# A change to a kernel

A Trainium2 kernel in raw Bass. Each change is traced through the code before it is run; then its result is given, and at the end why.

## The inputs

The reference program's inputs, by name, type and shape:

~~~text
x: float32 [128, 64, 128]
ctx_1024: float32 [128, 64, 128]
mask_BxS2_bf0: bool [128, 64]
L0_xattn_Wq: float32 [128, 1024]
L0_xattn_Wk: float32 [128, 1024]
L0_xattn_Wv: float32 [128, 1024]
L0_xattn_Wo: float32 [1024, 128]
L0_xattn_bo: float32 [128]
L0_ffn_ln_g: float32 [128]
L0_ffn_ln_b: float32 [128]
L0_ffn_rW: float32 [128, 8]
L0_ffn_rb: float32 [8]
L0_ffn_W1: float32 [8, 128, 256]
L0_ffn_b1: float32 [8, 256]
L0_ffn_W2: float32 [8, 256, 128]
L0_ffn_b2: float32 [8, 128]
~~~

## The kernel

This version passes the check below. Parts that the changes do not touch are left out, as marked.

~~~python
from contextlib import ExitStack
import concourse.bass as bass
from concourse import mybir
F32 = mybir.dt.float32
F32R = mybir.dt.float32r
BF16 = mybir.dt.bfloat16
U8 = mybir.dt.uint8
I32 = mybir.dt.int32
ALU = mybir.AluOpType
ACT = mybir.ActivationFunctionType
AX_X = mybir.AxisListType.X
P = 128
LN_EPS = 1e-5
NEG = -3.3895313892515355e38
TILE = 256
PAD_TOKEN = 20000.0
RING = 5
def pair_units(i):
    t, v, k = [f"T{i}{a}" for a in range(2)], [f"V{i}{a}" for a in range(4)], [f"K{i}{a}" for a in range(4)]
    if i % 2 == 0:
        rz, rl = (["RZ"], ["RL"]) if i == 2 else ([], [])
        return [f"P{i}", t[0], v[0], k[0], t[1]] + rz + [v[1], k[1], v[2], k[2]] + rl + [v[3], k[3]]
    rx = ["RX"] if i == 3 else []
    return [t[0], v[0], k[0], t[1]] + rx + [v[1], k[1], v[2], k[2], k[3], v[3]]
ORDER = [name for i in range(4) for name in pair_units(i)]
ORDER_START = ["P2"] + [f"K{i}{a}" for i in (2, 3) for a in range(4)]
ORDER_FIRST = [name for name in ORDER if name[0] != "R" and name not in ("T00", "T01")]
ORDER_LAST = [name for name in ORDER if name not in ORDER_START]
ORDER_TAIL = ["T00", "T01", "RZ", "RL", "RX"]
assert len(ORDER) % RING == 0 and ORDER[-RING:] == ORDER_FIRST[-RING:] and len(ORDER_FIRST) % RING == 0
def unit_owner(name):
    if name[0] == "K":
        return (0, 1) if name[2] == "0" else (1, 0)
    if name[0] == "V":
        return (2, 0)
    if name[0] == "P":
        return (2, 1)
    return {"T": (1, 0), "RZ": (1, 0), "RL": (0, 1), "RX": (0, 1)}[name if name[0] == "R" else "T"]
def total(order, who=None):
    return len(order) if who is None else sum(unit_owner(name)[who] for name in order)
class Group:
    def __init__(self, order, previous, base):
        self.order, self.previous, self.base = order, previous, base
        self.phase = 0 if previous is None else (
            len(ORDER_START) + len(ORDER_FIRST) + (len(ORDER_LAST) if order is ORDER_TAIL else 0)) % RING
    def count(self, who, n):
        return self.base(who) + total(self.order[:n], who)
    def done(self, name, who=None):
        return self.count(who, self.order.index(name) + 1)
    def freed(self, name):
        n = self.order.index(name) - RING
        if n < 0 and self.previous is None:
            return None
        before = self.order[n] if n >= 0 else self.previous[n]
        who = 1 if unit_owner(before)[1] else 0
        if n >= 0:
            return who, self.count(who, n + 1)
        return who, self.base(who) - (total(self.previous[n + 1:], who) if n < -1 else 0)
    def bank(self, name):
        return (self.phase + self.order.index(name)) % RING
def xattn_ffn_kernel(nc, x, ctx_in, mask, Wq, Wk, Wv, Wo, bo, ln_g, ln_b, rW, rb, W1, b1, W2, b2, out):
    B, S, D = x.shape
    INNER = Wq.shape[1]
    DH = 64
    H = INNER // DH
    E, _, HF = W1.shape
    FC = HF // P
    NP = B * S // P
    GP = 4
    NG = NP // GP
    TG = GP * P
    NTOK = B * S
    REGION = NTOK + TILE
    NB_MAX = NTOK // TILE
    NT = 2 * NTOK // TILE + E
    assert S == 64 and D == P and H == 16 and E == 8 and FC == 2 and NG == 16 and NT % 8 == 0
    x_t = x.rearrange("(n two) s d -> (two s) n d", two=2)
    c_t = ctx_in.rearrange("(n two) s d -> (two s) n d", two=2)
    out_t = out.rearrange("(n two) s d -> (two s) n d", two=2)
    CONSTS = 9 + 2 * E + 3 + 7
    TAB_NEXT, TAB_ALL = 1, 19
    with ExitStack() as es:
        def sb(name, shape, dt=F32):
            return es.enter_context(nc.sbuf_tensor(name, shape, dt))
        def sem(name):
            return es.enter_context(nc.semaphore(name))
        xs = sb("xs", [P, NP, D])
        c_in = sb("c_in", [P, GP, D])
        z = sb("z", [P, GP, D])
        SUB = 2 * P
        zT = [sb(f"zT{i}", [P, SUB]) for i in range(2)]
        cTh = [sb(f"cTh{i}", [P, SUB], F32R) for i in range(2)]
        cTl = [sb(f"cTl{i}", [P, SUB], F32R) for i in range(2)]
        Ah = sb("Ah", [P, H, D], F32R)
        Al = sb("Al", [P, H, D], F32R)
        Nh = sb("Nh", [P, 2, H // 2, D], F32R)
        Nl = sb("Nl", [P, 2, H // 2, D], F32R)
        kf = sb("kf", [P, H, TG])
        kfs = [kf[:, 8 * i:8 * i + 8, :].rearrange("p h t -> p (h t)").rearrange("p (h t) -> p h t", t=2 * P)
               for i in range(2)]
        vf = [sb(f"vf{i}", [P, 2, H // 2, D]) for i in range(2)]
        pr = [sb(f"pr{i}", [P, H, S]) for i in range(2)]
        pT = sb("pT", [P, H // 2, P])
        mask_b = sb("mask_b", [P, NP, S], BF16)
        B1, B2 = FC * D, FC * D + FC
        experts = sb("experts", [P, E, 2 * HF + B2 + D])
        upper_b = sb("upper_b", [P, P], BF16)
        ones_b = sb("ones_b", [P, P], BF16)
        b2_parts = sb("b2_parts", [3, E, D], BF16)
        not_first = sb("not_first", [3, 2])
        ident = sb("ident", [P, P])
        ident_b = sb("ident_b", [P, P], BF16)
        causal = sb("causal", [P, P])
        causal_q = sb("causal_q", [P, S])
        sel2 = sb("sel2", [2, P], BF16)
        bo_b = sb("bo_b", [P, D])
        rb_b = sb("rb_b", [P, E])
        rW_s = sb("rW_s", [P, E])
        vec_rows = sb("vec_rows", [E * FC + 2, P])
        vec_cols = sb("vec_cols", [P, E * FC + 2])
        b1c = vec_cols[:, 0:E * FC]
        gc = vec_cols[:, E * FC:E * FC + 1]
        bc = vec_cols[:, E * FC + 1:E * FC + 2]
        bc_wide = sb("bc_wide", [P, P])
        b1_sum = sb("b1_sum", [P, E * FC])
        rW_g = sb("rW_g", [P, E])
        rb_sum = sb("rb_sum", [P, E])
        rank = sb("rank", [P, E])
        region = sb("region", [P, E])
        half = sb("half", [P, GP])
        mx = sb("mx", [P, 2, H])
        sm = sb("sm", [P, 2, H])
        ri = sb("ri", [P, 2, H])
        norm = [dict(st=sb(f"st{i}", [P, GP, 6]), mv=sb(f"mv{i}", [P, GP, 2]), ve=sb(f"ve{i}", [P, GP]),
                     rs=sb(f"rs{i}", [P, GP])) for i in range(3)]
        xp = sb("xp", [P, GP, D])
        zrow = sb("zrow", [P, GP, D + 2])
# ... lines 138 to 154 left out
        mask_raw = es.enter_context(nc.sbuf_tensor("mask_raw", [2, NP, S], U8))
# ... lines 156 to 161 left out
        def part(*shape):
            n = 1
            for d in shape:
                n *= d
            cols = flat[:, cursor[0]:cursor[0] + n]
            cursor[0] += n
            assert cursor[0] <= H * TG
            if len(shape) == 1:
                return cols
            names = "abc"[:len(shape)]
            return cols.rearrange(f"p ({' '.join(names)}) -> p {' '.join(names)}",
                                  **dict(zip(names[1:], shape[1:])))
        TJ = TILE // P
# ... lines 175 to 179 left out
        DEEP = 4
        zin = [part(TJ, D + 2) for _ in range(DEEP)]
        w_f = [part(B2) for _ in range(DEEP)]
        y_sb = [part(TJ, D) for _ in range(DEEP)]
# ... lines 184 to 199 left out
        slots = nc.dram_tensor("slots", [REGION * E + TILE, D + 2], F32, kind="Internal").ap()
        mixed = nc.dram_tensor("mixed", [2 * B * S + DEEP * TILE, D], F32, kind="Internal").ap()
        bank = [es.enter_context(nc.psum_tensor(f"bank{i}", [P, 512], F32)) for i in range(8)]
        ring = bank[0:RING]
# ... lines 204 to 210 left out
        mrow_ok, mk_ps, mk_ok, cq_ok, vec_ps, vec_ok, w1_ok = (
            sem(n) for n in ("mrow_ok", "mk_ps", "mk_ok", "cq_ok", "vec_ps", "vec_ok", "w1_ok"))
        unit = sem("unit")
        act_ev = sem("act_ev")
        dve_ev = sem("dve_ev")
        sc_ps = sem("sc_ps")
# ... lines 217 to 243 left out
        out_s = [sem(f"out_s{i}") for i in range(DEEP)]
# ... lines 245 to 253 left out
        def aligned_loop(engine, first, end):
            return nc.Fori(first, end, engines=[engine], head_slot={engine: 0})
        ROUTE = 23
        FIN = GP + 1
        def after_first(who):
            return total(ORDER_START, who) + total(ORDER_FIRST, who)
        start = Group(ORDER_START, None, lambda who: 0)
        tail = Group(ORDER_TAIL, ORDER_LAST,
                     lambda who: after_first(who) + total(ORDER, who) * (NG - 2) + total(ORDER_LAST, who))
        def group_of(g, first=False, last=False):
            if first:
                return Group(ORDER_FIRST, ORDER_START, lambda who: total(ORDER_START, who))
            return Group(ORDER_LAST if last else ORDER, ORDER,
                         lambda who: after_first(who) + total(ORDER, who) * (g - 1))
        @block.sync
        def _(sp):
# ... lines 270 to 283 left out
            sp.dma_start(xs[:, GP:2 * GP, :], x_t[:, GP:2 * GP, :]).then_inc(ld_x, 16)
            def load_next(gr, g, last=False):
                sp.wait_ge(unit, gr.done("P0"))
                sp.dma_start(c_in[:, :, :], c_t[:, bass.ds(g * GP + GP, GP), :]).then_inc(ld_c, 16)
                if not last:
                    sp.wait_ge(st_ok, 9 * g + 18)
                    sp.dma_start(xs[:, bass.ds(g * GP + 2 * GP, GP), :],
                                 x_t[:, bass.ds(g * GP + 2 * GP, GP), :]).then_inc(ld_x, 16)
# ... lines 292 to 304 left out
            sp.wait_ge(tab, TAB_ALL)
            def load_tile(s, buf):
                row = sp.value_load(tile_row_i[0:1, bass.ds(s, 1)], min_val=0, max_val=REGION * E)
                sp.dma_start(zin[buf], slots[bass.ds(row, TILE), :].rearrange("(p j) c -> p j c", p=P)).then_inc(
                    zi[buf], 16)
            for s in range(DEEP):
# ... lines 311 to 317 left out
            for buf in range(DEEP):
                sp.wait_ge(out_s[buf], 16 * TJ * (NT // DEEP))
            def load_y(g, buf):
                sp.dma_start(y_in[buf], mixed[bass.ds(g * 2 * TG, 2 * TG), :].rearrange(
                    "(p k t) d -> p k t d", p=P, k=2)).then_inc(yl[buf], 16)
            for g in range(4):
                load_y(g, g)
# ... lines 325 to 335 left out
        def _(pool):
            pool.memset(ident[:, :], 0.0).then_inc(consts, 1)
            pool.memset(ident_b[:, :], 0.0).then_inc(consts, 1)
            pool.memset(causal[:, :], 0.0).then_inc(consts, 1)
            pool.memset(sel2[:, :], 1.0).then_inc(consts, 1)
# ... lines 341 to 369 left out
            def before_scatter():
                pool.tensor_tensor(idle_p[:, :], half[:, 0:1], half[:, 0:1], ALU.mult).then_inc(idle_ok, 1)
            def normalize(m, ready, n, src, dst, mid, dev, done):
                pool.wait_ge(ready, 9 * n + 9)
                pool.tensor_tensor(m["rs"][:, :], m["ve"][:, :], half[:, :], ALU.pow).then_inc(dev, 1)
                pool.tensor_tensor(dst, src, m["mv"][:, :, 0].unsqueeze(2).to_broadcast([P, GP, D]),
                                   ALU.subtract).then_inc(mid, 1)
                pool.wait_ge(mid, n + 1)
                pool.wait_ge(dev, n + 1)
                pool.tensor_tensor(dst, dst, m["rs"][:, :].unsqueeze(2).to_broadcast([P, GP, D]),
                                   ALU.mult).then_inc(done, GP)
            def prep(g, transposed=None):
                if transposed is not None:
                    pool.wait_ge(unit, transposed)
                normalize(norm[0], st_ok, g, xs[:, bass.ds(g * GP, GP), :], z[:, :, :], zc_ok, rs_ok, z_ok)
                pool.tensor_tensor(xs[:, bass.ds(g * GP, GP), :], xs[:, bass.ds(g * GP, GP), :],
                                   bo_b[:, :].unsqueeze(1).to_broadcast([P, GP, D]), ALU.add).then_inc(bo_ok, 1)
            def x1_norm(r, first=False):
                if not first:
                    pool.wait_ge(base_ok, r)
                    pool.wait_ge(s2_ok, 9 * r)
                normalize(norm[1], s1_ok, r, xs[:, bass.ds(r * GP, GP), :], xp[:, :, :], xc_ok, r1_ok, xp_ok)
            def z2_norm(r, rows=zrow, first=False):
                if not first:
                    pool.wait_ge(sent, 32 * GP * r)
                normalize(norm[2], s2_ok, r, xp[:, :, :], rows[:, :, 0:D], nc_ok, r2_ok, zn_ok)
                pool.tensor_tensor(xs[:, bass.ds(r * GP, GP), :], xs[:, bass.ds(r * GP, GP), :], xp[:, :, :],
                                   ALU.add).then_inc(base_ok, 1)
            def next_tokens(r):
                pool.wait_ge(sent, 32 * GP * r)
                pool.tensor_tensor(zrow[:, :, D], zrow[:, :, D], group_step[:, :], ALU.add).then_inc(tok_ok, 1)
                pool.wait_ge(tok_ok, r)
            def send_rows(rows, ix, first, end):
                for q in range(first, end):
                    k, t = q // GP, q % GP
                    pool.indirect_dma_start(
                        out=slots, out_offset=bass.IndirectOffsetOnAxis(ap=ix[:, k, t:t + 1], axis=0),
                        in_=rows[:, t, :], in_offset=None).then_inc(sent, 16)
            def send(r, rows=zrow, ix=slot_ix, upto=2 * GP):
                if not (isinstance(r, int) and r == 0):
                    pool.wait_ge(idle_ok, r)
                pool.wait_ge(zn_ok, GP * r + GP)
                pool.wait_ge(ix_ok, r + 1)
                before_scatter()
                send_rows(rows, ix, 0, upto)
# ... lines 415 to 431 left out
            send(NG - 3)
            x1_norm(NG - 2)
            z2_norm(NG - 2)
            next_tokens(NG - 2)
            send(NG - 2, upto=4)
            pool.wait_ge(unit, group_of(NG - 1, last=True).done("T31"))
            pool.iota(zlast[:, :, D], pattern=[[1, GP]], base=2 * TG * (NG - 1), channel_multiplier=2 * GP,
                      allow_small_or_imprecise_dtypes=True).then_inc(tok_ok, 1)
            x1_norm(NG - 1)
            send_rows(zrow, slot_ix, 4, 5)
            z2_norm(NG - 1, zlast, first=True)
            send_rows(zrow, slot_ix, 5, 2 * GP)
            pool.wait_ge(att_ps, 2 * NP)
            pool.iota(tile_no, pattern=[[1, NT]], base=0, channel_multiplier=0,
                      allow_small_or_imprecise_dtypes=True).then_inc(tn_ok, 1)
            pool.wait_ge(tok_ok, NG - 1)
            send(NG - 1, zlast, slot_ix_last)
            for s in range(NT):
                buf = s % DEEP
                pool.wait_ge(yi_ok, s + 1)
                pool.wait_ge(yv_ok, s + 1)
                for j in range(TJ):
                    pool.indirect_dma_start(
                        out=mixed, out_offset=bass.IndirectOffsetOnAxis(ap=ix_i[buf][:, j:j + 1], axis=0),
                        in_=y_sb[buf][:, j, :], in_offset=None).then_inc(out_s[buf], 16)
        @block.scalar
        def _(act):
            act.dma_start(mask_raw[:, :, :], mask.rearrange("(n two) s -> two n s", two=2)).then_inc(ld_m, 16)
            act.dma_start(vec_rows[0:E * FC, :], b1.rearrange("e (c p) -> (e c) p", p=P)).then_inc(ld_v, 16)
            act.dma_start(vec_rows[E * FC:E * FC + 1, :], ln_g.rearrange("(a d) -> a d", a=1)).then_inc(ld_v, 16)
            act.dma_start(vec_rows[E * FC + 1:E * FC + 2, :], ln_b.rearrange("(a d) -> a d", a=1)).then_inc(ld_v, 16)
            act.dma_start(bo_b[:, :], bo.rearrange("(a d) -> a d", a=1).to_broadcast([P, D])).then_inc(ld_v, 16)
            act.dma_start(rb_b[:, :], rb.rearrange("(a d) -> a d", a=1).to_broadcast([P, E])).then_inc(ld_v, 16)
            act.dma_start(rW_s[:, :], rW).then_inc(ld_v, 16)
            act.dma_start(experts[:, :, 2 * HF + B2:], b2.rearrange("(a e) d -> a e d", a=1).to_broadcast([P, E, D])).then_inc(ld_v, 16)
            def input_unit(gr, name, par):
                act.wait_ge(unit, gr.done(name))
                ps = ring[gr.bank(name)]
                act.activation(zT[par][:, :], ps[:, 0:SUB], ACT.Copy).then_inc(act_ev, 1)
                act.activation(cTh[par][:, :], ps[:, SUB:2 * SUB], ACT.Copy).then_inc(act_ev, 1)
            def key_unit(gr, name):
                act.wait_ge(unit, gr.done(name))
                u = 4 * (int(name[1]) % 2) + int(name[2])
                par = 1 - int(name[1]) // 2
                act.activation(kfs[par][:, 2 * u:2 * u + 2, :],
                               ring[gr.bank(name)].rearrange("p (h t) -> p h t", h=2), ACT.Copy).then_inc(act_ev, 1)
            for k in range(3):
                act.wait_ge(pro_t, k + 1)
                act.activation(wT[:, k // 2, 4 * (k % 2):4 * (k % 2) + 4, :],
                               bank[k].rearrange("p (j n) -> p j n", n=P), ACT.Copy).then_inc(pro_tc, 1)
            Ap = Ah[:, :, :].rearrange("p (q two) d -> p two q d", two=2)
            for k in range(8):
                act.wait_ge(pro_m, k + 1)
                src = bank[k].rearrange("p (j n) -> p j n", n=D)
                if k < 4:
                    act.activation(Ap[:, k // 2, 4 * (k % 2):4 * (k % 2) + 4, :], src, ACT.Copy,
                                   scale=DH ** -0.5).then_inc(pro_h, 1)
                else:
                    act.activation(Nh[:, (k - 4) // 2, 4 * (k % 2):4 * (k % 2) + 4, :], src,
                                   ACT.Copy).then_inc(pro_h, 1)
            def r_unit(gr):
                act.wait_ge(unit, gr.done("RZ"))
                act.activation(z2T[:, :], ring[gr.bank("RZ")][:, :], ACT.Copy).then_inc(act_ev, 1)
            def r_exp(r):
                act.wait_ge(lg_ok, r + 1)
                act.activation(rt[:, 1], rt[:, 0], ACT.Exp).then_inc(ex_ok, 1)
            def t_unit(gr, name, n, t):
                act.wait_ge(unit, gr.done(name))
                if not (isinstance(n, int) and n == 0):
                    act.wait_ge(att_ps, 2 * n + t - 1)
                act.activation(pT[:, 4 * t:4 * t + 4, :], ring[gr.bank(name)].rearrange("p (j n) -> p j n", n=P),
                               ACT.Copy).then_inc(act_ev, 1)
            def value_unit(gr, name, n, par):
                act.wait_ge(unit, gr.done(name))
                k = int(name[2])
                if k == 0 and not (isinstance(n, int) and n < 2):
                    act.wait_ge(att_ps, 2 * n - 2)
                par_h, q4 = k // 2, k % 2
                for b in range(2):
                    act.activation(vf[par][64 * par_h:64 * par_h + 64, b, 4 * q4:4 * q4 + 4, :],
                                   ring[gr.bank(name)][64 * b:64 * b + 64, :].rearrange("p (j n) -> p j n", n=D),
                                   ACT.Copy).then_inc(act_ev, 1)
            def exp_half(n, par, t):
                act.wait_ge(shifted, 2 * n + t + 1)
                act.activation(pr[par][:, 8 * t:8 * t + 8, :], pr[par][:, 8 * t:8 * t + 8, :],
                               ACT.Exp).then_inc(exped, 1)
            def group(g, first=False, last=False):
                gr, r = group_of(g, first, last), g - 1
                for i in range(GP):
                    n, par = GP * g + i, i % 2
                    if first and i < 2:
                        if i == 0:
                            act.wait_ge(mk_ps, 8)
                        else:
                            act.wait_ge(w1_ok, 5)
                    if i % 2 == 0 and not (last and i == 2):
# ... lines 528 to 564 left out
            def hi_part(s, deep):
                act.wait_ge(ct_ps, s + 1)
                if not isinstance(s, int) or s >= DEEP:
                    act.wait_ge(up_ps, s - DEEP + 1)
                act.activation(z_hi[deep], bank[deep % 2][:, 0:TILE], ACT.Copy).then_inc(ch_hi, 1)
            def hidden(s, deep):
                act.wait_ge(up_ps, s + 1)
                if not isinstance(s, int) or s >= DEEP:
                    act.wait_ge(dn_ps, s - DEEP + 1)
                for c in range(FC):
                    act.activation(hid[deep][:, c, :], bank[2 + deep % 2][:, c * TILE:(c + 1) * TILE], ACT.Gelu,
                                   bias=w_f[deep][:, B1 + c:B1 + c + 1]).then_inc(gl_ok, 1)
            def results(s, deep):
                act.wait_ge(dn_ps, s + 1)
                if not isinstance(s, int) or s >= DEEP:
                    act.wait_ge(out_s[deep], 4 * TJ * (s - deep))
                act.activation(y_sb[deep], bank[4 + deep % 2][:, 0:TJ * D].rearrange("p (j d) -> p j d", d=D),
                               ACT.Copy).then_inc(yv_ok, 1)
            for s in range(2 * DEEP):
                hi_part(s, s % DEEP)
# ... lines 585 to 596 left out
            results(NT - 1, DEEP - 1)
            def scale_second(g, buf):
                act.wait_ge(yl[buf], 4 * (g - buf) + 16)
                for t in range(GP):
                    act.activation(y_in[buf][:, 1, t, :], y_in[buf][:, 1, t, :], ACT.Copy,
                                   scale=wgt[:, 1, bass.ds(g * GP + t, 1)]).then_inc(ysc, 1)
# ... lines 603 to 607 left out
        def _(pe):
            def split_product(ps, lh, ll, rh, rl):
                pe.matmul(ps, lh, rh, start=True, stop=False)
                pe.matmul(ps, lh, rl, start=False, stop=False)
                return pe.matmul(ps, ll, rh, start=False, stop=True)
# ... lines 613 to 641 left out
            def ring_free(gr, name):
                before = gr.freed(name)
                if before is not None:
                    pe.wait_ge(dve_ev if before[0] else act_ev, before[1])
            def input_unit(gr, name, g, half):
                ring_free(gr, name)
                ps = ring[gr.bank(name)]
                pe.wait_ge(z_ok, GP * g + GP)
                for t in range(2):
                    pe.transpose(ps[:, t * P:(t + 1) * P], z[:, 2 * half + t, :], ident[:, :])
                pe.wait_ge(ld_c, 16 * g + 16)
                for t in range(2):
                    last = pe.transpose(ps[:, SUB + t * P:SUB + (t + 1) * P], c_in[:, 2 * half + t, :], ident[:, :])
                last.then_inc(unit, 1)
            def r_transposes(gr, r, rows=zrow):
                ring_free(gr, "RZ")
                ps = ring[gr.bank("RZ")]
                pe.wait_ge(zn_ok, GP * r + GP)
                for t in range(GP):
                    last = pe.transpose(ps[:, t * P:(t + 1) * P], rows[:, t, 0:D], ident[:, :])
                last.then_inc(unit, 1)
            def r_logits(gr):
                ring_free(gr, "RL")
                ps = ring[gr.bank("RL")]
                pe.wait_ge(act_ev, gr.done("RZ", 0))
                for t in range(GP):
                    last = pe.matmul(ps[:, t * E:(t + 1) * E], z2T[:, t * P:(t + 1) * P], rW_g[:, :],
                                     start=True, stop=True)
                last.then_inc(unit, 1)
            def r_ranks(gr, r):
                ring_free(gr, "RX")
                ps = ring[gr.bank("RX")]
                pe.wait_ge(ch_ok, r + 1)
                pe.matmul(ps[:, 0:GP * E].rearrange("p (t e) -> p t e", e=E), upper_b[:, :], chosen_b[:, :, :],
                          start=True, stop=False, skip_group_check=True)
                for t in range(GP - 1):
                    later = GP - 1 - t
                    pe.matmul(ps[:, (t + 1) * E:GP * E].rearrange("p (t e) -> p t e", e=E), ones_b[:, :],
                              chosen_b[:, t, :].unsqueeze(1).to_broadcast([P, later, E]),
                              start=False, stop=(t == GP - 2), skip_group_check=True)
                for t in range(GP):
                    last = pe.matmul(ps[:, GP * E:GP * E + E], ones_b[:, :], chosen_b[:, t, :],
                                     start=(t == 0), stop=(t == GP - 1), skip_group_check=True)
                last.then_inc(unit, 1)
            def t_half(gr, name, n, par, t):
                ring_free(gr, name)
                ps = ring[gr.bank(name)]
                pe.wait_ge(probs, 2 * n + t + 1)
                for q in range(4):
                    j = 4 * t + q
                    last = pe.transpose(ps[:, q * P:(q + 1) * P],
                                        pr[par][:, 2 * j:2 * j + 2, :].rearrange("p a s -> p (a s)"), ident[:, :])
                last.then_inc(unit, 1)
            def attend(n, par):
                if not (isinstance(n, int) and n == 0):
                    pe.wait_ge(att_ok, n)
                for t in range(2):
                    for j in range(4 * t, 4 * t + 4):
                        for b in range(2):
                            last = pe.matmul(o_ps[64 * b:64 * b + 64, 0:D], pT[:, j, 64 * b:64 * b + 64],
                                             vf[par][:, b, j, :], start=(j == 0), stop=(j == H // 2 - 1),
                                             skip_group_check=True)
                    last.then_inc(att_ps, 1)
            def scores(n, i):
                par, at = i // 2, P * (i % 2)
                heads = [s_ps[hf][:, :].rearrange("p (h s) -> p h s", s=S) for hf in range(2)]
                mrow = mask_b[:, n, :].unsqueeze(1).to_broadcast([P, 8, S])
                for hf in range(2):
                    if not (isinstance(n, int) and n == 0):
                        pe.wait_ge(shifted, 2 * n + hf - 1)
                    pe.matmul(heads[hf], ident_b[:, :], mrow, start=True, stop=False, skip_group_check=True)
                for hf in range(2):
                    for b in range(2):
                        cols = slice(at + 64 * b, at + 64 * b + 64)
                        last = pe.matmul(heads[hf][64 * b:64 * b + 64], zT[par][:, cols],
                                         kfs[par][:, 8 * hf:8 * hf + 8, cols],
                                         start=False, stop=True, skip_group_check=True)
                    last.then_inc(sc_ps, 1)
            def value_unit(gr, name, i):
                ring_free(gr, name)
                k, par = int(name[2]), i // 2
                toks = slice(P * (i % 2), P * (i % 2) + P)
                heads = (slice(None), k // 2, slice(4 * (k % 2), 4 * (k % 2) + 4), slice(None))
                split_product(ring[gr.bank(name)][:, :].rearrange("p (j n) -> p j n", n=D),
                              cTh[par][:, toks], cTl[par][:, toks], Nh[heads], Nl[heads]).then_inc(unit, 1)
            def key_unit(gr, name):
                ring_free(gr, name)
                u, par = 4 * (int(name[1]) % 2) + int(name[2]), 1 - int(name[1]) // 2
                for a in range(2):
                    last = split_product(ring[gr.bank(name)][:, SUB * a:SUB * (a + 1)], Ah[:, 2 * u + a, :],
                                         Al[:, 2 * u + a, :], cTh[par][:, :], cTl[par][:, :])
                last.then_inc(unit, 1)
            def group(g, first=False, last=False):
                gr, r = group_of(g, first, last), g - 1
                kept = start if first else group_of(0, True) if isinstance(g, int) and g == 1 else group_of(g - 1)
                for i in range(GP):
                    n, par = GP * g + i, i % 2
                    if f"P{i}" in gr.order:
                        input_unit(gr, f"P{i}", g + i // 2, 1 - i // 2)
                    if first and i == 0:
                        pe.wait_ge(fold_ok, 1)
                    if i % 2 == 0:
                        keys = kept if i == 0 else gr
                        pe.wait_ge(act_ev, keys.done("K33" if i == 0 else "K13", 0))
                        pe.wait_ge(dve_ev, keys.done("K30" if i == 0 else "K10", 1))
                    scores(n, i)
                    keyed = not (last and i >= 2)
# ... lines 749 to 767 left out
                    if not (first and i == 0):
                        pe.wait_ge(act_ev, gr.done(f"T{i}1", 0))
                        attend(n - 1, 1 - par)
                    if i == 2 and not first:
# ... lines 772 to 789 left out
            for t in range(2):
                t_half(tail, f"T0{t}", NP - 1, 1, t)
            pe.wait_ge(act_ev, tail.done("T01", 0))
            attend(NP - 1, 1)
            r_transposes(tail, NG - 1, zlast)
# ... lines 795 to 801 left out
            def rows_t(s, deep):
                pe.wait_ge(zi[deep], 4 * (s - deep) + 16)
                if not isinstance(s, int) or s >= 2:
                    pe.wait_ge(cl_lo, s - 1)
                for j in range(TJ):
                    last = pe.transpose(bank[deep % 2][:, j * P:(j + 1) * P], zin[deep][:, j, 0:D], ident[:, :])
                last.then_inc(ct_ps, 1)
            def up(s, deep):
                pe.wait_ge(cl_lo, s + 1)
                pe.wait_ge(wc_ok, 3 * s + 3)
                if not isinstance(s, int) or s >= 2:
                    pe.wait_ge(gl_ok, FC * (s - 1))
                for c in range(FC):
                    last = split_product(bank[2 + deep % 2][:, c * TILE:(c + 1) * TILE],
                                         w_r[deep][:, c * P:(c + 1) * P], w_r[deep][:, HF + c * P:HF + (c + 1) * P],
                                         z_hi[deep], z_lo[deep])
                last.then_inc(up_ps, 1)
            def down(s, deep):
                pe.wait_ge(gl_ok, FC * (s + 1))
                if not isinstance(s, int) or s >= 2:
                    pe.wait_ge(yv_ok, s - 1)
                for j in range(TJ):
                    for c in range(FC):
                        pe.matmul(bank[4 + deep % 2][:, j * D:(j + 1) * D],
                                  hid[deep][:, c, j * P:(j + 1) * P], w_f[deep][:, c * D:(c + 1) * D],
                                  start=(c == 0), stop=False)
                    last = pe.matmul(bank[4 + deep % 2][:, j * D:(j + 1) * D], ones_b[0:3, :], w_b[deep][:, :],
                                     start=False, stop=True)
                last.then_inc(dn_ps, 1)
# ... lines 831 to 846 left out
        def _(dve):
            def norm_stats(src, m, done, g):
                for t in range(GP):
                    dve.bn_stats(m["st"][:, t, :], src(t)).then_inc(done, 1)
                dve.wait_ge(done, 9 * g + 4)
                dve.memset(idle[:, :], 0.0)
                for t in range(GP):
                    dve.bn_aggr(m["mv"][:, t, :], m["st"][:, t, :]).then_inc(done, 1)
                dve.wait_ge(done, 9 * g + 8)
                dve.tensor_scalar(m["ve"][:, :], m["mv"][:, :, 1], LN_EPS, None, ALU.add).then_inc(done, 1)
            def prep_stats(g):
                dve.wait_ge(ld_x, 16 * g + 16)
                norm_stats(lambda t: xs[:, g * GP + t, :], norm[0], st_ok, g)
# ... lines 860 to 863 left out
            def split_w1(k):
                if k == 0:
                    dve.wait_ge(ld_e, 16 * (E + 1))
                    dve.tensor_scalar(w1_raw, w1_raw, gc, None, ALU.mult).then_inc(w1_ok, 1)
                elif k == 1:
                    dve.wait_ge(w1_ok, 3)
                    dve.tensor_copy(experts[:, :, 0:HF].bitcast(F32R), w1_raw).then_inc(w1_ok, 1)
                else:
                    dve.wait_ge(w1_ok, 4)
                    dve.tensor_tensor(experts[:, :, HF:2 * HF].bitcast(F32R), w1_raw, experts[:, :, 0:HF],
                                      ALU.subtract).then_inc(w1_ok, 1)
            def split_b2():
                dve.tensor_scalar(not_first[:, :], upper_b[0:3, 1:3], 1.0, None, ALU.subtract).then_inc(b2_ok, 1)
                b2 = experts[0:3, :, 2 * HF + B2:]
                for k in range(2):
                    dve.tensor_copy(b2_parts[:, :, :], b2).then_inc(b2_ok, 1)
                    dve.wait_ge(b2_ok, 2 * k + 2)
                    dve.scalar_tensor_tensor(out=b2, in0=b2_parts[:, :, :], scalar=not_first[:, k:k + 1], in1=b2,
                                             op0=ALU.mult, op1=ALU.add).then_inc(b2_ok, 1)
                    dve.wait_ge(b2_ok, 2 * k + 3)
                dve.tensor_copy(b2_parts[:, :, :], b2).then_inc(b2_ok, 1)
            prep_stats(0)
            dve.wait_ge(ld_m, 16)
            for k in range(2):
                dve.tensor_scalar(mask_row[:, 32 * k:32 * k + 32, :], mask_raw[:, 32 * k:32 * k + 32, :], NEG, None,
                                  ALU.mult).then_inc(mrow_ok, 1)
            dve.wait_ge(consts, CONSTS)
            for b in range(2):
                dve.tensor_copy(causal_q[64 * b:64 * b + 64, :],
                                causal[64 * b:64 * b + 64, 64 * b:64 * b + 64]).then_inc(cq_ok, 1)
            Ahp = Ah[:, :, :].rearrange("p (q two) d -> p two q d", two=2)
            Alp = Al[:, :, :].rearrange("p (q two) d -> p two q d", two=2)
            for k in range(8):
                dve.wait_ge(pro_h, k + 1)
                src = bank[k].rearrange("p (j n) -> p j n", n=D)
                js = slice(4 * (k % 2), 4 * (k % 2) + 4)
                if k < 4:
                    dve.scalar_tensor_tensor(out=Alp[:, k // 2, js, :], in0=src, scalar=DH ** -0.5,
                                             in1=Ahp[:, k // 2, js, :].bitcast(F32), op0=ALU.mult,
                                             op1=ALU.subtract).then_inc(pro_l, 1)
                else:
                    dve.tensor_tensor(Nl[:, (k - 4) // 2, js, :], src, Nh[:, (k - 4) // 2, js, :].bitcast(F32),
                                      ALU.subtract).then_inc(pro_l, 1)
                if k == 3:
                    dve.wait_ge(vec_ps, 1)
                    dve.tensor_copy(vec_cols[:, :], bank[7][:, 0:E * FC + 2]).then_inc(vec_ok, 1)
                    dve.wait_ge(vec_ok, 1)
                    dve.tensor_copy(bc_wide[:, :], bc.to_broadcast([P, P])).then_inc(vec_ok, 1)
            dve.wait_ge(cq_ok, 2)
            for k in range(8):
                dve.wait_ge(mk_ps, k + 1)
                dve.tensor_tensor(mask_b[:, 8 * k:8 * k + 8, :], bank[k].rearrange("p (n s) -> p n s", s=S),
                                  causal_q[:, :].unsqueeze(1).to_broadcast([P, 8, S]), ALU.min).then_inc(mk_ok, 1)
            def input_unit(gr, name, par):
                dve.wait_ge(act_ev, gr.done(name, 0))
                dve.tensor_tensor(cTl[par][:, :], ring[gr.bank(name)][:, SUB:2 * SUB], cTh[par][:, :].bitcast(F32),
                                  ALU.subtract).then_inc(dve_ev, 1)
            def key_unit(gr, name):
                dve.wait_ge(unit, gr.done(name))
                u, par = 4 * (int(name[1]) % 2) + int(name[2]), 1 - int(name[1]) // 2
                dve.tensor_copy(kfs[par][:, 2 * u:2 * u + 2, :],
                                ring[gr.bank(name)].rearrange("p (h t) -> p h t", h=2)).then_inc(dve_ev, 1)
            def add_attention(n):
                dve.wait_ge(att_ps, 2 * n + 2)
                dve.tensor_tensor(xs[:, n, :], o_ps[:, 0:D], xs[:, n, :], ALU.add).then_inc(att_ok, 1)
            def shift_half(n, par, t):
                hs = slice(8 * t, 8 * t + 8)
                src = s_ps[t][:, :].rearrange("p (h s) -> p h s", s=S)
                dve.wait_ge(sc_ps, 2 * n + t + 1)
                dve.reduce_max(mx[:, par, hs], src, AX_X).then_inc(sm_st, 1)
                dve.wait_ge(sm_st, 6 * n + t + 1)
                dve.tensor_tensor(pr[par][:, hs, :], src, mx[:, par, hs].unsqueeze(2).to_broadcast([P, 8, S]),
                                  ALU.subtract).then_inc(shifted, 1)
            def normalize_half(n, par, t):
                hs = slice(8 * t, 8 * t + 8)
                dve.wait_ge(exped, 2 * n + t + 1)
                dve.reduce_sum(sm[:, par, hs], pr[par][:, hs, :], AX_X).then_inc(sm_st, 1)
                dve.wait_ge(sm_st, 6 * n + 2 * t + 3)
                dve.reciprocal(ri[:, par, hs], sm[:, par, hs]).then_inc(sm_st, 1)
                dve.wait_ge(sm_st, 6 * n + 2 * t + 4)
                dve.tensor_tensor(pr[par][:, hs, :], pr[par][:, hs, :],
                                  ri[:, par, hs].unsqueeze(2).to_broadcast([P, 8, S]), ALU.mult).then_inc(probs, 1)
            wide_ranks = rank[:, :].unsqueeze(1).to_broadcast([P, GP, E])
            def wide(a):
                return a.unsqueeze(2).to_broadcast([P, GP, E])
            class Chain:
                def __init__(self, r, at):
                    self.r, self.at = r, at
                def step(self, ins):
                    self.at += 1
                    ins.then_inc(rt_ok, 1)
                    dve.wait_ge(rt_ok, ROUTE * self.r + self.at)
            def route_a(gr, r, rows=zrow, first=False):
                ch = Chain(r, 0)
                ps = ring[gr.bank("RL")]
                dve.wait_ge(unit, gr.done("RL"))
                dve.tensor_tensor(rt[:, 2], ps[:, 0:GP * E].rearrange("p (t e) -> p t e", e=E),
                                  rb_sum[:, :].unsqueeze(1).to_broadcast([P, GP, E]), ALU.add).then_inc(dve_ev, 1)
                dve.wait_ge(dve_ev, gr.done("RL", 1))
                ch.step(dve.reduce_max(rq[:, 0], rt[:, 2], AX_X))
# ... lines 964 to 971 left out
                ch.step(dve.scalar_tensor_tensor(out=rt[:, 5], in0=rt[:, 4], scalar=-1e30, in1=rt[:, 0],
                                                 op0=ALU.mult, op1=ALU.add))
                ch.step(dve.reduce_max(rq[:, 2], rt[:, 5], AX_X))
                ch.step(dve.tensor_tensor(rt[:, 6], rt[:, 5], wide(rq[:, 2]), ALU.is_equal))
                ch.step(dve.tensor_tensor(rt[:, 6], rt[:, 6], wide_ranks, ALU.mult))
                ch.step(dve.reduce_max(rq[:, 3], rt[:, 6], AX_X))
                ch.step(dve.tensor_tensor(rt[:, 5], wide_ranks, wide(rq[:, 3]), ALU.is_equal))
                dve.tensor_tensor(chosen_b[:, :, :], rt[:, 4], rt[:, 5], ALU.add).then_inc(ch_ok, 1)
                assert ch.at == 10
            def route_b(r):
# ... lines 982 to 991 left out
                for k in range(2):
                    dve.tensor_tensor(rt[:, 8 if k else 6], rt[:, 7], rt[:, 4 + k], ALU.mult).then_inc(rt_ok, 1)
                ch.at += 2
                dve.wait_ge(rt_ok, ROUTE * r + ch.at)
                for k in range(2):
                    ins = dve.reduce_sum(wgt[:, k, bass.ds(r * GP, GP)], rt[:, 8 if k else 6], AX_X)
# ... lines 998 to 1000 left out
            def route_c(gr, r, ix=slot_ix):
# ... lines 1002 to 1006 left out
                dve.tensor_tensor(next_slot[:, :], ps[:, GP * E:GP * E + E], next_slot[:, :],
                                  ALU.add).then_inc(dve_ev, 1)
                for k in range(2):
                    dve.tensor_tensor(rt[:, 8 + k], rt[:, 2], rt[:, 4 + k], ALU.mult).then_inc(rt_ok, 1)
                ch.at += 2
                dve.wait_ge(rt_ok, ROUTE * r + ch.at)
                for k in range(2):
                    dve.reduce_sum(rq[:, 4 + k], rt[:, 8 + k], AX_X).then_inc(sl_ok, 1)
                dve.wait_ge(sl_ok, 2 * r + 2)
                dve.tensor_copy(ix[:, :, :], rq[:, 4:6]).then_inc(ix_ok, 1)
                assert ch.at == 13
            def group(g, first=False, last=False):
                gr, r = group_of(g, first, last), g - 1
                second = isinstance(g, int) and g == 1
                kept = group_of(0, True) if second else group_of(g - 1)
                for i in range(GP):
# ... lines 1023 to 1038 left out
                    if not (first and i < 2):
                        dve.wait_ge(unit, (gr if i else kept).done(f"T{i - 1 if i else 3}1"))
                    shift_half(n, par, 0)
                    shift_half(n, par, 1)
# ... lines 1043 to 1057 left out
            dve.wait_ge(fold_ps, 1)
            dve.tensor_tensor(rb_sum[:, :], bank[6][:, 0:E], rb_b[:, :], ALU.add).then_inc(fold_ok, 1)
            dve.tensor_scalar(rW_g[:, :], rW_s[:, :], gc, None, ALU.mult).then_inc(w1_ok, 1)
            dve.tensor_copy(next_slot[:, :], region[:, :]).then_inc(w1_ok, 1)
            for name in ORDER_START[1:]:
# ... lines 1063 to 1079 left out
            def step(ins):
                count[0] += 1
                ins.then_inc(tab, 1)
                dve.wait_ge(tab, count[0])
# ... lines 1084 to 1112 left out
            dve.tensor_tensor(experts[:, :, 2 * HF + B1:2 * HF + B2],
                              bank[6][:, 0:E * FC].rearrange("p (e c) -> p e c", c=FC),
                              b1c.rearrange("p (e c) -> p e c", c=FC), ALU.add).then_inc(w1_ok, 1)
            dve.wait_ge(w1_ok, 6)
            dve.wait_ge(b2_ok, 6)
            def weights(s, deep):
                e = dve.value_load(tile_e_i[0:1, bass.ds(s, 1)], min_val=0, max_val=E - 1)
                src = experts[:, bass.ds(e, 1), :].rearrange("p a c -> p (a c)")
                if not isinstance(s, int) or s >= DEEP:
                    dve.wait_ge(dn_ps, s - DEEP + 1)
                dve.tensor_copy(w_r[deep], src[:, 0:2 * HF]).then_inc(wc_ok, 1)
                dve.tensor_copy(w_f[deep], src[:, 2 * HF:2 * HF + B2]).then_inc(wc_ok, 1)
                dve.tensor_copy(w_b[deep][:, :], b2_parts[:, bass.ds(e, 1), :].rearrange("p a d -> p (a d)")).then_inc(
                    wc_ok, 1)
            def lo_part(s, deep):
                dve.wait_ge(ch_hi, s + 1)
                if not isinstance(s, int) or s >= DEEP:
                    dve.wait_ge(up_ps, s - DEEP + 1)
                dve.tensor_tensor(z_lo[deep], bank[deep % 2][:, 0:TILE], z_hi[deep].bitcast(F32),
                                  ALU.subtract).then_inc(cl_lo, 1)
            def destinations(s, deep):
                dve.wait_ge(zi[deep], 4 * (s - deep) + 16)
                dve.tensor_scalar(ix_f[deep][:, 0, :], zin[deep][:, :, D + 1], tile_code[:, bass.ds(s, 1)],
                                  float(-GP), ALU.is_equal, ALU.mult).then_inc(yi_st, 1)
                dve.wait_ge(yi_st, 2 * s + 1)
                dve.scalar_tensor_tensor(out=ix_f[deep][:, 1, :], in0=ix_f[deep][:, 0, :], scalar=float(GP),
                                         in1=zin[deep][:, :, D], op0=ALU.add, op1=ALU.add).then_inc(yi_st, 1)
            def places(s, deep):
                dve.wait_ge(yi_st, 2 * s + 2)
                if not isinstance(s, int) or s >= DEEP:
                    dve.wait_ge(out_s[deep], 4 * TJ * (s - deep))
                dve.tensor_tensor(ix_i[deep][:, :], ix_f[deep][:, 1, :], pad_ix[:, deep, :], ALU.min).then_inc(yi_ok, 1)
            def tile_in(s, deep):
                weights(s, deep)
                destinations(s, deep)
                lo_part(s, deep)
# ... lines 1149 to 1156 left out
            for s in range(NT - 3, NT):
                places(s, s % DEEP)
            def add_experts(g, buf):
                dve.wait_ge(yl[buf], 4 * (g - buf) + 16)
                for t in range(GP):
                    dve.scalar_tensor_tensor(
                        out=xs[:, g * GP + t, :], in0=y_in[buf][:, 0, t, :],
                        scalar=wgt[:, 0, bass.ds(g * GP + t, 1)], in1=xs[:, g * GP + t, :],
                        op0=ALU.mult, op1=ALU.add).then_inc(fin, 1)
                dve.wait_ge(ysc, GP * g + GP)
                dve.wait_ge(fin, FIN * g + GP)
                base = xs[:, bass.ds(g * GP, GP), :]
                dve.tensor_tensor(base, y_in[buf][:, 1], base, ALU.add).then_inc(fin, 1)
            dve.wait_ge(base_ok, NG)
            with aligned_loop(mybir.EngineType.DVE, 0, NG // 4) as gg:
                for buf in range(4):
                    add_experts(4 * gg + buf, buf)
_INS = ['x', 'ctx_1024', 'mask_BxS2_bf0', 'L0_xattn_Wq', 'L0_xattn_Wk', 'L0_xattn_Wv', 'L0_xattn_Wo', 'L0_xattn_bo',
        'L0_ffn_ln_g', 'L0_ffn_ln_b', 'L0_ffn_rW', 'L0_ffn_rb', 'L0_ffn_W1', 'L0_ffn_b1', 'L0_ffn_W2', 'L0_ffn_b2']
_OUTS = [((128, 64, 128), 'float32')]
def kernel(**inputs):
# ... lines 1178 to 1183 left out
    for name in _INS:
        a = _np.ascontiguousarray(inputs[name])
        arrays[f"in_{name}_dram"] = a
        args.append(nc.dram_tensor(f"in_{name}_dram", a.shape, _mybir.dt.from_np(a.dtype), kind="ExternalInput").ap())
    for i, (shape, dtype) in enumerate(_OUTS):
        dt = _mybir.dt.from_np(_np.dtype(dtype))
        args.append(nc.dram_tensor(f"out_{i}_dram", shape, dt, kind="ExternalOutput").ap())
# ... lines 1191 to 1195 left out
~~~

## The check

Each version is built for the chip and then run in the instruction-level simulator with its race detector on. The run must end, and the outputs must be finite and agree with the reference within bounds. A version can fail by a data race, a semaphore race, a deadlock, NaN or inf, wrong values, a read of memory that it has not written, or a refusal by the build. The simulator fills memory that was never written with NaN and refuses most reads of bytes that still belong to an earlier tile. The race detector takes semaphore waits and drains, with what follows from them, as order. Queue order serves between TensorE's matmuls and transposes, except in the row-tile case below; on another engine it does not order a compute instruction's write after an earlier compute instruction's read, whatever the distance. It also counts as data races, when nothing orders them, two engines on one PSUM bank and 32-partition quadrant, reads included; two matmuls from different row tiles of one tiling mode into one bank and quadrant; and two Pool instructions in which different Q7 cores both read or both write the same 16 partitions, the cores being counted from each operand's start partition. A wait on an engine's compute instruction covers its earlier compute instructions. Most reads of SBUF or PSUM bytes last written under another tensor's name are refused, padding included.

## Change 1, to the kernel above

~~~diff
--- before.py
+++ after.py
@@ -453,7 +453,7 @@
                 for j in range(TJ):
                     pool.indirect_dma_start(
                         out=mixed, out_offset=bass.IndirectOffsetOnAxis(ap=ix_i[buf][:, j:j + 1], axis=0),
-                        in_=y_sb[buf][:, j, :], in_offset=None).then_inc(out_s[buf], 16)
+                        in_=y_sb[buf][:, j, :], in_offset=None, compute_op=ALU.add).then_inc(out_s[buf], 16)
         @block.scalar
         def _(act):
             act.dma_start(mask_raw[:, :, :], mask.rearrange("(n two) s -> two n s", two=2)).then_inc(ld_m, 16)
~~~

### Trace

1. The diff has one hunk, in the final Pool loop `for s in range(NT)`. The indirect scatter from `y_sb[buf][:, j, :]` (SBUF, F32) to `mixed` (Internal DRAM, F32) gains `compute_op=ALU.add`. Index `ix_i[buf][:, j:j + 1]`, semaphore `out_s[buf]` and increment 16 stay. No PSUM bank, shape or pool size changes.

2. Sizes: NG = 16 and GP = 4 give NP = 64, so B = 128, S = 64 and NTOK = 8192. TILE = 256, TJ = 2, DEEP = 4, and NT = 2*8192/256 + 8 = 72. `mixed` has 2*8192 + 4*256 = 17408 rows: 16384 token rows and 1024 extra ones. The loop issues 144 scatters of 128 rows each.

3. Is the accumulate legal here? The Trainium skill's DMA page ties per-element accumulate to SWDGE, issued from GpSimd, and it discusses indirect accumulate-add. Both sides are F32, and neither is PSUM. The issuer is `pool`. Nothing found points to a refusal by the build.

4. Do the counts still close? For s = 0, buf 0: Pool waits for `yi_ok` 1 and `yv_ok` 1, then two scatters bring `out_s[0]` to 32. At s = 4, `results` waits for `4 * TJ * (s - deep)` = 8*4 = 32. At s = 37, deep = 1: 8*36 = 288, which equals 9 earlier uses times 32. At s = 71, deep = 3: 8*68 = 544 = 17*32. The final SP wait is `16 * TJ * (NT // DEEP)` = 32*18 = 576 = 18*32. The operation adds no increment, so no hang comes from this.

5. Does the accumulating operation race with another scatter on the same rows? It now reads the destination as well as writing it. Could s = 0 and s = 4 share the pad rows of buffer 0? `places(4, 0)` waits for `out_s[0]` at 32 before `yi_ok` 5, and Pool waits for `yi_ok` at 5 before it issues. That orders them by full completion. Pad rows of neighbouring tiles come from `pad_ix[:, deep, :]`, indexed by deep; the lines filling `pad_ix` are left out, though DEEP*TILE = 1024 extra rows is exactly one row per deep, partition and j. Token rows number 2*8192, one per token and choice, so each is named once. No overlapping pair is shown.

6. What does the accumulate read? It adds `y_sb` to the bytes already in `mixed`. The declaration is `nc.dram_tensor("mixed", [2 * B * S + DEEP * TILE, D], F32, kind="Internal")`: no initial value. Who writes it before s = 0? In the printed lines, the Pool scatter is the only writer. The only other access is `load_y`, a read through `mixed[bass.ds(g * 2 * TG, 2 * TG), :]`, after the `out_s` waits. Earlier scatters by `send_rows` name `slots`, another tensor. Plain stores needed no previous contents, so the base version had no need to clear it. Parts of the SP and Pool setup are left out (270 to 283, 292 to 304, 341 to 369), and a clear there cannot be excluded, but none is printed.

7. Following the first trip: s = 0, j = 0 scatters up to 128 rows. Each destination token row has never been written and holds NaN in the simulator. NaN + y = NaN is written back. A middle trip, s = 37, meets other token rows, each for the first time, with the same outcome. At s = 71 the same holds for any real rows; pad rows of buffer 3 are met again, but they already hold NaN. Every token row is therefore NaN, since each gets exactly one contribution.

8. Do these values reach the output? `load_y(0, 0)` reads rows 0 to 1023, `2 * TG` with TG = 512, all token rows. `scale_second` multiplies `y_in[buf][:, 1, t, :]` by `wgt`, leaving NaN. `add_experts` computes `y_in[buf][:, 0, t, :]` times `wgt[:, 0, ...]` plus `xs`, and then adds `y_in[buf][:, 1]`. NaN survives both, and `xs` carries the result. Masking by a weight of zero would not help, because 0*NaN is NaN.

9. Is this G or E? The accumulating DMA reads memory never written, which the simulator fills with NaN; no earlier tile's ownership covers this separate DRAM tensor. The symptom is thus a NaN value in `mixed`, then `y_in`, then the output, rather than an out-of-bounds access or a stale-tile refusal.

10. Weighing: legality, semaphore counts and row ordering show no fault. The uninitialised read is certain on every schedule unless an unseen line clears `mixed`. The forecast is NaN, with a refused unwritten read as the second possibility.

Verdict before the run: it produces NaN or inf (chance of passing: 6 in 100).

### Result

The version produced NaN or inf.

~~~text
NonfiniteError: mixed has 131072 nan elements, 100%
~~~

## Trying a fix

Steps 6 to 8 found it. The 131072 elements are the 1024 rows of 128 columns that one `load_y` reads from `mixed`. The repair must zero all 17408 rows before Pool's first accumulate; `xp` is a suitable source, idle until `x1_norm`.

~~~diff
--- before.py
+++ after.py
@@ -212,4 +212,7 @@
             sem(n) for n in ("mrow_ok", "mk_ps", "mk_ok", "cq_ok", "vec_ps", "vec_ok", "w1_ok"))
         unit = sem("unit")
+        blank_ok = sem("blank_ok")
+        clear_ok = sem("clear_ok")
+        CLEARS = (2 * B * S + DEEP * TILE) // TG
         act_ev = sem("act_ev")
         dve_ev = sem("dve_ev")
@@ -283,4 +286,8 @@
             sp.wait_ge(st_ok, 9)
             sp.dma_start(xs[:, GP:2 * GP, :], x_t[:, GP:2 * GP, :]).then_inc(ld_x, 16)
+            sp.wait_ge(blank_ok, 1)
+            for q in range(CLEARS):
+                sp.dma_start(mixed[bass.ds(q * TG, TG), :].rearrange("(p t) d -> p t d", p=P),
+                             xp[:, :, :]).then_inc(clear_ok, 16)
             def load_next(gr, g, last=False):
                 sp.wait_ge(unit, gr.done("P0"))
@@ -335,4 +342,5 @@
         @block.gpsimd
         def _(pool):
+            pool.memset(xp[:, :, :], 0.0).then_inc(blank_ok, 1)
             pool.memset(ident[:, :], 0.0).then_inc(consts, 1)
             pool.memset(ident_b[:, :], 0.0).then_inc(consts, 1)
@@ -386,4 +394,5 @@
                                    bo_b[:, :].unsqueeze(1).to_broadcast([P, GP, D]), ALU.add).then_inc(bo_ok, 1)
             def x1_norm(r, first=False):
+                pool.wait_ge(clear_ok, 16 * CLEARS)
                 if not first:
                     pool.wait_ge(base_ok, r)
~~~

The 34 stores of 512 rows cover 17408 rows exactly. Pool waits for all 544 counts before it overwrites `xp`, and so before any scatter into `mixed`, so each token row becomes 0 + y. No SBUF is added. The risks are two more semaphores and a left-out early use of `xp`. The pad rows appear ordered by `out_s`, so passing is likely. Chance of passing: 77 in 100.

The patched version passed the check.

The run confirms that clearing `mixed` first removes the NaN and that no race or wrong value lay behind it; it was not run on a chip. The patch cures the fault and keeps the accumulate. SP now issues its later loads after the 34 stores, and `x1_norm` waits for those stores. The try said that all 17408 rows must be zeroed, which is more than needed: `load_y` reads only the 16384 token rows, and in the printed lines nothing but the accumulates themselves reads the 1024 extra rows. That `xp` is "idle until `x1_norm`" was partly a guess at left-out lines. With another zero source, the wait could move to just before `for s in range(NT)`.

## Why change 1 failed

The deciding rule, that an accumulate reads its destination and writes it later, comes from the Trainium skill's "DMA: Bandwidth & Descriptors"; the NaN fill comes from the check. Before the change the plain scatter overwrote each row and never needed the old contents.

A chip would be harmed too. Nothing printed clears the tensor, so the add would take in whatever bytes the DRAM held, finite or not (not run).

The trace in hindsight. The forecast was right. Steps 6 and 7 decided it, and both hold.

Steps 5 and 7 relied on the unprinted filling of `pad_ix`, and step 6 on no clear being hidden in left-out lines. The result settles the latter: a cleared `mixed` would not show 100% NaN. It also settles the doubt in step 3, since the build accepted the accumulate. Step 8's path to the output was needed only as far as `load_y`, because the message already stops at `mixed`. Step 9 went too far in the same way: the reported symptom is NaN in `mixed`, not in `y_in` or the output.

Step 5 asked about a race between accumulating scatters; the first run ended at the NaN of a `load_y`, after the `out_s` waits for all of them, and reported none. The patched version keeps the accumulate and passed, so the check found none.

To carry over. When a plain DMA write becomes an accumulating one, look for the line that initialises, before its first add, every destination row that is read later; a buffer that was only ever overwritten may have none.
